# A change to a kernel

A Trainium2 kernel in raw Bass. Each change is traced through the code before it is run; then its result is given, and at the end why.

## The inputs

From the reference program:

~~~python
kernel_name = 'mk_perceiver_d1_seqx_r4_6d8b02'
~~~

The reference program's inputs, by name, type and shape:

~~~text
x: float32 [4, 256, 256]
ctx_768: float32 [4, 4096, 192]
L0_xattn_Wq: float32 [256, 256]
L0_xattn_bq: float32 [256]
L0_xattn_Wk: float32 [192, 256]
L0_xattn_bk: float32 [256]
L0_xattn_Wv: float32 [192, 256]
L0_xattn_bv: float32 [256]
L0_xattn_Wo: float32 [256, 256]
L0_xattn_bo: float32 [256]
L0_attn_Wk: float32 [256, 256]
L0_attn_Wq: float32 [256, 256]
L0_attn_Wv: float32 [256, 256]
L0_attn_Wo: float32 [256, 256]
L0_attn_bo: float32 [256]
L0_attn_kln_g: float32 [16]
L0_attn_kln_b: float32 [16]
L0_attn_qln_g: float32 [16]
L0_attn_qln_b: float32 [16]
L0_ffn_slot_init: float32 [64, 256]
L0_ffn_w1: float32 [512, 128]
L0_ffn_b1: float32 [128]
L0_ffn_w2: float32 [128, 64]
L0_ffn_b2: float32 [64]
L0_ffn_tau: float32 [1]
L0_ffn_Wih: float32 [768, 256]
L0_ffn_Whh: float32 [768, 256]
L0_ffn_bih: float32 [768]
L0_ffn_bhh: float32 [768]
L0_ffn_wq: float32 [256, 64]
L0_ffn_bq: float32 [64]
L0_ffn_wk: float32 [256, 64]
L0_ffn_bk: float32 [64]
L0_ffn_wv: float32 [256, 256]
L0_ffn_bv: float32 [256]
L0_ffn_ln_g: float32 [256]
L0_ffn_ln_b: float32 [256]
L0_ffn_wvp: float32 [256, 256]
L0_ffn_bvp: float32 [256]
L0_ffn_wo: float32 [256, 256]
L0_ffn_bo: float32 [256]
~~~

## The kernel

This version passes the check below. Parts that the changes do not touch are left out, as marked.

~~~python
from contextlib import ExitStack
import concourse.bass as bass
from concourse import mybir
ALU = mybir.AluOpType
ACT = mybir.ActivationFunctionType
F32 = mybir.dt.float32
BF16 = mybir.dt.bfloat16
I32 = mybir.dt.int32
AX = mybir.AxisListType
P = 128
B, T, D = 4, 256, 256
S, C = 4096, 192
H = 16
DH = D // H
VW = DH + 1
NT = B * T // P
QT = T // P
C2 = C - P
# ... lines 19 to 24 stand in the diff
LD = 12
AHEAD = UQ + LD
NP = 11 * UQ + 48 + AHEAD
RB = 12
# ... lines 29 to 35 left out
def build(nc, a, out):
    with ExitStack() as ctx:
# ... lines 38 to 49 left out
        kps = psum("kps")
        banks.close()
        setA, setB = psum("setA", 4), psum("setB", 4)
        x_sb = sb("x_sb", [P, NT, D])
        xn = sb("xn", [P, NT, D])
# ... lines 55 to 60 left out
        prob = sb("prob", [P, 8, 512])
# ... lines 62 to 70 left out
        ctx4 = sb("ctx4", [P, 4, 2, CH])
        wk = sb("wk", [P, 2, D])
        wv = sb("wv", [P, 2, D])
# ... lines 74 to 76 left out
        bk2 = sb("bk2", [P, 2])
# ... lines 78 to 80 left out
        kres = kraw[:, 1536:2560].rearrange("p (n g t) -> p n g t", n=2, g=2)
# ... lines 82 to 85 left out
        def parts_of(c):
            if c >= KLEAD or c % 8 < 2:
                return kparts[:, c % 2, :, :, :]
            return kspare[:, c % 2, :, :, :] if c % 8 < 4 else kprob[:, c % 8 - 4, :, :, :]
# ... lines 90 to 111 left out
        identb = sb("identb", [P, P], BF16)
        shrow = sb("shrow", [P, P], BF16)
        negclip = sb("negclip", [P, 1])
        epsc = sb("epsc", [P, 1])
        onescol = sb("onescol", [P, 1])
# ... lines 117 to 123 stand in the diff
        slotT = wqflat[:, 0:256].rearrange("p (c s) -> p c s", c=2)
        slots = wqflat[:, 256:512]
# ... lines 126 to 134 left out
        bias = {}
        at = 0
        for name, n in (("L0_ffn_b1", FH), ("L0_ffn_bq", QS), ("L0_ffn_bk", QS), ("L0_ffn_bv", D)):
            bias[name] = brow[0:1, at:at + n]
# ... lines 139 to 149 left out
        free_v = v_raw[:, 8704:16896]
        v2e = free_v[:, 0:2048].rearrange("p (t d) -> p t d", t=NT)
# ... lines 152 to 158 stand in the diff
        shT = low_vh[:, 1024:2048]
        sel = cflat[:, 1344:1600].bitcast(BF16).rearrange("p (r k) -> p r k", r=4)
# ... lines 161 to 170 left out
        gate_bias = xn[:, 0:6, :].rearrange("p t d -> p (t d)").rearrange("p (n w) -> p n w", n=2)
# ... lines 172 to 218 left out
        consts, rest_set, bqs_set = sem("consts"), sem("rest_set"), sem("bqs_set")
# ... lines 220 to 223 left out
        rows_set, ones_set, vcol_set = sem("rows_set"), sem("ones_set"), sem("vcol_set")
        ctx_in = [sem(f"ctx_in{n}") for n in range(4)]
        k_ps, k_1, k_r, k_2, k_3 = (sem(f"k_{n}") for n in ("ps", "1", "res", "2", "3"))
# ... lines 227 to 231 left out
        m_row, m_clip, m_1, m_res, m_2, m_3 = (sem(f"m_{n}") for n in ("row", "clip", "1", "res", "2", "3"))
# ... lines 233 to 246 left out
        v2_zero, a_ps, a_max, a_part, sel_set, shT_ps, shT_out, a_exp, p_used, o2_rc, o2_out = (
            sem(f"a_{n}") for n in ("zero", "ps", "max", "part", "sel", "shT_ps", "shT_out", "exp", "p_used",
# ... lines 249 to 267 left out
        def ctx_sem(c):
            for first, n, count in ((16, 0, 0), (12, 1, 64), (8, 0, 64), (4, 3, 32), (2, 2, 32), (1, 1, 32), (0, 0, 32)):
                if c >= first and c < 16:
# ... lines 271 to 277 stand in the diff
            if c < KLEAD:
                return (kscr_w + spare_w)[c % 8], 32 * (c // 8 + 1)
            return kscr_w[c % 2], 32 * (3 + (c - KLEAD) // 2 + 1)
        def fill(m):
# ... lines 282 to 284 left out
        def bank_of_max(n):
            return mxb[n % 2] if n < NP else (mxb[0], mxb[1], kps)[(n - NP) % 3]
        def block_in(n):
            return stacks_in[n % 4], 64 * (n // 4 + 1)
        def k_job(q, k):
            c = KLEAD + 4 * q + k // 2
            return c if k % 2 == 0 and c < NCH else None
        def v_job(q, k):
# ... lines 293 to 302 stand in the diff
                if parted(q, k) is not None:
                    parted_at[q, k] = len(parted_at)
        def parts_ready(q, k):
            return part_step, 7 + 6 * (parted_at[q, k] + 1)
        @block.sync
        def _(sp):
            early = v_raw[:, 0:8704].rearrange("p (c w) -> p c w", w=544)
            def load_early(first, end, n):
                sp.dma_start(early[:, first:end, 0:CH],
                             a["ctxT"][first:end, 0:P, :].rearrange("c p t -> p c t")).then_inc(ctx_in[n], 16)
                sp.dma_start(early[0:C2, first:end, CH:2 * CH],
                             a["ctxT"][first:end, P:C, :].rearrange("c p t -> p c t")).then_inc(ctx_in[n], 16)
# ... lines 315 to 322 left out
            def load_ctx(slot, c):
                sp.dma_start(ctx4[:, slot, 0, :], a["ctxT"][c, 0:P, :]).then_inc(ctx_in[slot], 16)
                sp.dma_start(ctx4[0:C2, slot, 1, :], a["ctxT"][c, P:C, :]).then_inc(ctx_in[slot], 16)
            def load_parted(slot, c):
                sp.dma_start(ctx4[:, slot, 0, :], a["ctxT"][c, 0:P, :]).then_inc(ctx_in[slot], 16)
                for half in (slice(0, C2), slice(C2, P)):
                    sp.dma_start(ctx4[half, slot, 1, :], a["ctxT"][c, P:C, :]).then_inc(ctx_in[slot], 16)
            def write_k(c):
                sp.wait_ge(k_3, c + 1)
                for g in range(2):
                    sp.dma_start(kscr[g * P:(g + 1) * P, :, c * CH:(c + 1) * CH],
                                 parts_of(c)[:, g, :, :]).then_inc(written(c)[0], 16)
# ... lines 335 to 342 left out
            def load_block(n):
                q, k = n // 8, n % 8
                b, r0 = q // 4, 64 * (q % 4)
                for c in (16 * b + 2 * k, 16 * b + 2 * k + 1):
                    sp.wait_ge(*written(c))
                src = kscr[r0:r0 + 64, :, b * S + k * 512:b * S + (k + 1) * 512]
                cols = slice(n % RB * 512, n % RB * 512 + 512)
                done = block_in(n)[0]
# ... lines 351 to 356 left out
            def load_q(q):
                b, r0, to = q // 4, 64 * (q % 4), 4 * (q % 3)
                cols = slice(b * T, (b + 1) * T)
# ... lines 360 to 362 left out
                sp.dma_start(qst[0:48, to:to + 4, :],
                             qscr1[r0:r0 + 64, :, cols].rearrange("(j d) r t -> (d r) j t", j=4)).then_inc(qst_in, 16)
                for n, scr in enumerate((qscr2, qscr2, qscr3)):
                    sp.dma_start(qst[48 + 16 * n:64 + 16 * n, to:to + 4, :],
                                 scr[r0:r0 + 64, cols].rearrange("(j d) t -> d j t", j=4)).then_inc(qst_in, 16)
            sp.dma_start(wk[:, 0, :], a["L0_xattn_Wk"][0:P, :]).then_inc(w_in, 16)
            load_early(0, 1, 0)
            sp.dma_start(wk[0:C2, 1, :], a["L0_xattn_Wk"][P:C, :]).then_inc(w_in, 16)
            sp.dma_start(wk[C2:C2 + 1, 1, :], a["L0_xattn_bk"].rearrange("(o n) -> o n", o=1)).then_inc(w_in, 16)
# ... lines 372 to 387 left out
            for c in range(16, KLEAD):
                slot = late_slot[c]
                sp.wait_ge(ctx_in[slot], ctx_sem(c)[1] - 32)
                load_ctx(slot, c)
# ... lines 392 to 400 left out
            load_q(2)
            for n, name in enumerate(("L0_xattn_bo", "L0_attn_bo", "L0_ffn_bo")):
# ... lines 403 to 413 stand in the diff
                    if 8 * q + k + RB < 8 * NQ:
                        load_block(8 * q + k + RB)
                    if k == 0 and 3 <= q + 2 < NQ:
                        load_q(q + 2)
                    if k % 2 == 1 and k_job(q, k - 1) is not None:
# ... lines 419 to 425 stand in the diff
                        sp.wait_ge(v_ps, c + 1)
                        load_parted(2 + c % 2, c + 2)
# ... lines 428 to 445 left out
                    if q == 12 and k == 2:
                        for c in (NCH - 2, NCH - 1):
                            sp.wait_ge(*written(c))
                        for name, row in bias.items():
                            sp.dma_start(row, a[name].rearrange("(o n) -> o n", o=1)).then_inc(rows_in, 16)
# ... lines 451 to 464 left out
        def _(pool):
# ... lines 466 to 468 left out
            pool.affine_select(out=ident[:, :], in_=ident[:, :], compare_op=ALU.not_equal, fill=1.0, base=0,
                               pattern=[[-1, P]], channel_multiplier=1).then_inc(consts, 1)
            early = v_raw[:, 0:8704].rearrange("p (c w) -> p c w", w=544)
            pool.wait_ge(consts, 3)
            pool.memset(early[C2:C2 + 1, 3:16, CH:2 * CH], 1.0).then_inc(consts, 1)
            pool.wait_ge(consts, 4)
            pool.memset(ctx4[C2:C2 + 1, :, 1, :], 1.0).then_inc(consts, 1)
            pool.wait_ge(consts, 5)
            pool.memset(identb[:, :], 0.0).then_inc(consts, 1)
            pool.memset(negclip[:, :], -CLIP).then_inc(consts, 1)
            pool.wait_ge(consts, 7)
# ... lines 480 to 486 stand in the diff
                                   ALU.subtract).then_inc(k_3, 1)
            def q_split(b):
                cols = slice(b * T, (b + 1) * T)
                pool.wait_ge(q_full, 2 * (b + 1))
                pool.tensor_copy(q1[:, :, cols], q_sb[:, :, cols]).then_inc(q_1, 1)
                pool.wait_ge(q_1, b + 1)
                pool.tensor_tensor(qres[:, :, cols], q_sb[:, :, cols], q1[:, :, cols], ALU.subtract).then_inc(q_r1, 1)
                pool.wait_ge(q_r1, b + 1)
                pool.tensor_copy(q2[:, :, cols], qres[:, :, cols]).then_inc(q_2, 1)
                pool.wait_ge(q_2, b + 1)
                pool.tensor_tensor(q3[:, :, cols], qres[:, :, cols], q2[:, :, cols], ALU.subtract).then_inc(q_3, 1)
            def add_bias(k):
                pool.wait_ge(ln_xn, NT * (k + 1))
                for n in range(4):
                    xs = x_sb[:, 2 * n:2 * n + 2, :]
                    pool.tensor_tensor(xs, xs, bo[:, k, :].unsqueeze(1).to_broadcast([P, 2, D]),
                                       ALU.add).then_inc(x_bias, 1)
# ... lines 504 to 515 left out
            pool.tensor_tensor(w_raw[low_rows, :, :], w_raw[low_rows, :, :], w_p[low_rows, :, 0, :],
                               ALU.subtract).then_inc(part_step, 1)
            pool.wait_ge(part_step, 3)
            pool.tensor_tensor(w_raw[high_rows, :, :], w_raw[high_rows, :, :], w_p[high_rows, :, 1, :],
                               ALU.subtract).then_inc(part_step, 1)
# ... lines 521 to 525 left out
            pool.tensor_tensor(w_p[high_rows, :, 0, :], w_raw[high_rows, :, :], w_mid[high_rows, :, :],
                               ALU.subtract).then_inc(part_step, 1)
            pool.wait_ge(part_step, 7)
            def ctx_split(q, k):
                if k > 7:
                    q, k = q + 1, k - 8
                if q == NQ or parted(q, k) is None:
                    return
                c, m = parted(q, k), k % 2
                raw, to = ctx4[:, 2 * m + c % 2, 1, :], ctx_p[:, m, c % 2, :, :]
                before = 7 + 6 * parted_at[q, k]
                pool.wait_ge(*(v_ctx_sem(c) if m else k_ctx_sem(c)))
                pool.tensor_copy(to[:, 0, :], raw).then_inc(part_step, 1)
                pool.wait_ge(part_step, before + 1)
                pool.tensor_copy(to[low_rows, 1, :], raw[low_rows, :]).then_inc(part_step, 1)
                pool.wait_ge(part_step, before + 2)
                pool.tensor_tensor(raw, raw, to[:, 0, :], ALU.subtract).then_inc(part_step, 1)
                pool.wait_ge(part_step, before + 3)
                pool.tensor_copy(to[high_rows, 1, :], raw[high_rows, :]).then_inc(part_step, 1)
                pool.wait_ge(part_step, before + 4)
                pool.tensor_copy(to[low_rows, 2, :], raw[low_rows, :]).then_inc(part_step, 1)
                pool.wait_ge(part_step, before + 5)
                pool.tensor_tensor(to[high_rows, 2, :], raw[high_rows, :], to[high_rows, 1, :],
# ... lines 549 to 558 stand in the diff
            pool.memset(v4[:, 32:64, :, DH:VW], 1.0).then_inc(vcol_set, 1)
            def clip(n):
# ... lines 561 to 568 left out
                pool.tensor_tensor(p, p, bound, ALU.subtract).then_inc(clip_step, 1)
# ... lines 570 to 572 left out
                pool.tensor_tensor(p, p, bound, ALU.add).then_inc(clip_done, 1)
            for q in range(NQ):
                pool.wait_ge(flag_set, q + 1)
                clipping = pool.value_load(flag[0:1, 0:1])
                with pool.If(clipping != 0):
                    for t in range(UQ):
                        if t % 8 == 0:
                            ctx_split(q, t // 8 + 2)
                        clip(q * UQ + t)
                        if t % 16 == 14 and k_job(q, t // 16 * 2) is not None:
                            k_split(k_job(q, t // 16 * 2))
                with pool.Else():
                    pool.sem_inc(clip_step, 3 * UQ)
                    pool.sem_inc(clip_done, UQ)
                    for k in range(8):
                        ctx_split(q, k + 2)
                        if k % 2 == 0 and k_job(q, k) is not None:
                            k_split(k_job(q, k))
                if q == 0:
                    pool.wait_ge(bo_in, 48)
# ... lines 593 to 599 stand in the diff
                    pool.memset(causal, 0.0).then_inc(rest_set, 1)
                    pool.memset(halfones[:, :, :], 0.0).then_inc(rest_set, 1)
                    pool.memset(apart, 0.0).then_inc(rest_set, 1)
                    pool.wait_ge(rest_set, 6)
                    for n in range(2):
                        pool.memset(apart[n * SL:(n + 1) * SL, (1 - n) * SL:(2 - n) * SL], -1e30).then_inc(rest_set, 1)
                        pool.wait_ge(rest_set, 7 + n)
                    for e in range(2):
                        pool.memset(halfones[:, e, e * DH:(e + 1) * DH], 1.0).then_inc(rest_set, 1)
                    for n, (rep, width, base) in enumerate(((8, DH, 0), (4, 2 * DH, 0), (4, 2 * DH, DH))):
                        pool.affine_select(out=spread[:, n, :].rearrange("d (r c) -> d r c", r=rep),
# ... lines 611 to 621 stand in the diff
                            pool.wait_ge(sel_set, 1 + 3 * j + part)
                            pool.affine_select(out=sel, in_=sel, compare_op=ALU.not_equal, fill=1.0,
                                               base=-(32 * j + part), pattern=[[-3, 4], [0, P]],
                                               channel_multiplier=1).then_inc(sel_set, 1)
# ... lines 626 to 629 left out
            pool.wait_ge(xnT_ps, 8)
            pool.wait_ge(ln_xn, 2 * NT)
# ... lines 632 to 637 stand in the diff
            pool.tensor_tensor(lexp, lexp, lsum[:, :, 1:2].to_broadcast([P, NT, SL]), ALU.mult).then_inc(l_sum, 1)
        @block.scalar
        def _(act):
# ... lines 641 to 644 left out
            act.dma_start(wv[:, 0, :], a["L0_xattn_Wv"][0:P, :]).then_inc(wv_in, 16)
            act.dma_start(wv[0:C2, 1, :], a["L0_xattn_Wv"][P:C, :]).then_inc(wv_in, 16)
            def deviation(first, end):
                act.wait_ge(ln_ag, end)
                act.activation(rstd[:, first:end, 0], mv[:, first:end, 1], ACT.Sqrt, bias=epsc[:, :]).then_inc(ln_sq, 1)
# ... lines 650 to 653 left out
            def queries(b):
                act.wait_ge(bqs_set, 1)
                act.wait_ge(q_ps, b + 1)
                for g in range(2):
                    act.activation(q_sb[:, g, b * T:(b + 1) * T], misc[:, g * T:(g + 1) * T], ACT.Identity,
                                   bias=bqs[:, g:g + 1], scale=DH ** -0.5).then_inc(q_full, 1)
            def k_first(c):
# ... lines 661 to 674 stand in the diff
                    act.wait_ge(qscr_w, 256)
                if c >= 32:
# ... lines 677 to 684 left out
            def low_bound(q, pair):
                act.wait_ge(low_ps, 2 * q + pair + 1)
                wait(act, clip_done, UQ * q)
                act.activation(low[:, 2 * pair:2 * pair + 2, :], misc[:, :].rearrange("p (j t) -> p j t", j=2),
                               ACT.Exp, bias=negclip[:, :]).then_inc(low_set, 1)
# ... lines 690 to 694 left out
            def load_early(first, end, n):
                act.wait_ge(ctx_in[n], 32)
                act.dma_start(early[:, first:end, 0:CH],
                              a["ctxT"][first:end, 0:P, :].rearrange("c p t -> p c t")).then_inc(ctx_in[n], 16)
                act.dma_start(early[0:C2, first:end, CH:2 * CH],
                              a["ctxT"][first:end, P:C, :].rearrange("c p t -> p c t")).then_inc(ctx_in[n], 16)
            def load_first(n):
                act.wait_ge(*written(2 * n))
                act.wait_ge(*written(2 * n + 1))
                src = kscr[0:64, :, n * 512:(n + 1) * 512]
                cols = slice(n * 512, n * 512 + 512)
                done = block_in(n)[0]
                if n >= 4:
                    act.wait_ge(done, 64)
                act.dma_start(kst[0:48, :, cols], src.rearrange("(j d) r t -> (d r) j t", j=4)).then_inc(done, 16)
                for m, r in enumerate((0, 1, 0)):
                    act.dma_start(kst[48 + 16 * m:64 + 16 * m, :, cols],
                                  src[:, r:r + 1, :].rearrange("(j d) r t -> (d r) j t", j=4)).then_inc(done, 16)
# ... lines 713 to 760 left out
            for n in range(NU):
# ... lines 762 to 765 left out
                act.activation(exps(n), st[n % 3][:, :], ACT.Exp).then_inc(exp_done, 1)
                if t == 2:
                    low_bound(q, 0)
                if t == 4 and q > 0:
# ... lines 770 to 778 stand in the diff
                        v_copy(kps, c)
                if t == 60 and q + 1 < NQ:
# ... lines 781 to 783 left out
            def root(k, half):
                act.wait_ge(ln_ag, NT * k + half.stop)
                act.activation(rstd[:, half, 0], mv[:, half, 1], ACT.Sqrt, bias=epsc[:, :]).then_inc(ln_sq, 1)
# ... lines 787 to 801 left out
            def values_out(n):
                act.wait_ge(v2_ps, n + 1)
                act.wait_ge(v2_zero, 2)
# ... lines 805 to 824 left out
            for m in range(4):
                act.wait_ge(kqT_ps, 2 * m + 2)
                for e in range(2):
                    act.activation((qeT, qoT)[e][:, :, m * T:(m + 1) * T],
                                   (acc, kps, st[1], mxb[0])[m][:, :].rearrange("p (g t) -> p g t", g=2), ACT.Identity,
                                   bias=gbp[:, 1 + e, 1:2], scale=gbp[:, 1 + e, 0:1]).then_inc(qT_out, 1)
            act.wait_ge(sel_set, 14)
            def shift_turned(b):
                at = (setB[:, 0:2, 3 * P:4 * P], setA[:, 2:4, 3 * P:4 * P])[b // 3]
                act.wait_ge(a_max, 8 * b + 14) if b < 3 else act.wait_ge(shT_ps, 1)
                act.activation(shT[:, b * T:(b + 1) * T].rearrange("p (n q) -> p n q", n=2), at,
                               ACT.Copy).then_inc(shT_out, 1)
            for b in range(3):
# ... lines 838 to 846 stand in the diff
            root(2, slice(6, NT))
            for n in range(2):
# ... lines 849 to 851 left out
            for n in range(2):
                act.wait_ge(h_ps, n + 1)
                act.activation(hT[:, n * 512:(n + 1) * 512], (mxb[1], acc)[n][:, :], ACT.Gelu,
                               bias=cvec[:, :]).then_inc(h_out, 1)
            act.wait_ge(l_sub, 1)
            act.activation(e8, e8, ACT.Exp).then_inc(l_exp, 1)
            act.wait_ge(l_sub, 2)
            act.activation(lexp, lsub, ACT.Exp).then_inc(l_exp, 1)
# ... lines 860 to 872 left out
            act.activation(att, att, ACT.Exp).then_inc(c_exp, 1)
            act.wait_ge(ln_ag, 3 * NT + 2)
            act.activation(rstd[:, 0:2, 0], mv[:, 0:2, 1], ACT.Sqrt, bias=epsc[:, :]).then_inc(ln_sq, 1)
# ... lines 876 to 879 left out
        def _(dve):
            early = v_raw[:, 0:8704].rearrange("p (c w) -> p c w", w=544)
            dve.memset(early[C2:C2 + 1, 0:3, CH:2 * CH], 1.0).then_inc(rows_set, 1)
            dve.memset(kst[96:99, 0, 0:512], 1.0).then_inc(ones_set, 1)
            dve.memset(shrow[:, :], 0.0).then_inc(rows_set, 1)
# ... lines 885 to 901 stand in the diff
                for j in range(first, end):
                    dve.wait_ge(ln_st, j + 1)
                    dve.bn_aggr(mv[:, j, :], stats[:, j, :]).then_inc(ln_ag, 1)
            def norm_scale(first, end, n):
# ... lines 906 to 908 left out
                for j in range(first, end):
                    dve.tensor_scalar(xn[:, j, :], x_sb[:, j, :], mv[:, j, 0:1], rstd[:, j, 1:2],
                                      ALU.subtract, ALU.mult).then_inc(ln_xn, 1)
# ... lines 912 to 925 left out
            def shift_step(q, t):
# ... lines 927 to 938 left out
                elif t == 55:
                    dve.wait_ge(m_1, q + 1)
                    dve.scalar_tensor_tensor(sres[:, :, :], shift[:, :, :], -1.0, sparts[:, :, :, 0],
                                             ALU.mult, ALU.subtract).then_inc(m_res, 1)
# ... lines 943 to 974 left out
            done = misc[:, 0:T].rearrange("p (n j d) -> p n j d", n=QT, j=4)
# ... lines 976 to 1008 left out
            for m in range(AHEAD):
# ... lines 1010 to 1013 left out
                if m % 2 == 0 and 4 <= m < 16:
                    j = m // 2
                    dve.wait_ge(ln_rc, 2)
                    dve.tensor_scalar(xn[:, j, :], x_sb[:, j, :], mv[:, j, 0:1], rstd[:, j, 1:2],
                                      ALU.subtract, ALU.mult).then_inc(ln_xn, 1)
# ... lines 1019 to 1025 left out
            def add_norm(k, banks):
                def add(n):
# ... lines 1028 to 1030 left out
                    dve.tensor_tensor(xs, xs, banks[n][:, :], ALU.add).then_inc(x_new, 1)
# ... lines 1032 to 1038 left out
            add = add_norm(0, (mxb[0], mxb[1], kps, acc))
            def turned_out(n):
# ... lines 1041 to 1044 left out
                for c in range(2):
                    done = dve.tensor_scalar(xnT[:, c, n * T:(n + 1) * T],
                                             (mxb[0], mxb[1], kps, mxb[1])[n][:, c * T:(c + 1) * T], bv2[:, c:c + 1],
                                             None, ALU.add)
                done.then_inc(xnT_dve, 1)
            def scale(first, end):
                for j in range(first, end):
                    dve.tensor_scalar(xn[:, j, :], x_sb[:, j, :], mv[:, j, 0:1], rstd[:, j, 1:2],
                                      ALU.subtract, ALU.mult).then_inc(ln_xn, 1)
            for n in range(NU):
# ... lines 1055 to 1060 left out
                    dve.tensor_scalar(flag[0:1, :], flagf[0:1, :], NEAR, None, ALU.is_gt).then_inc(flag_set, 1)
                if t == 10 and q > 0:
# ... lines 1063 to 1071 stand in the diff
                elif t == 2:
                    slot_constants()
                elif t == 4:
                    centre_weights()
                elif t == 8:
# ... lines 1077 to 1080 left out
                elif t == 16:
                    dve.wait_ge(rows_in, 16 * (len(bias) + 2))
                    dve.wait_ge(g_pre_ps, 1)
                    dve.tensor_tensor(gpre[0], mxb[1][:, :], gate_bias[:, 0, 0:2 * D], ALU.add).then_inc(g_pre_out, 1)
                    dve.wait_ge(g_pre_out, 1)
                    dve.tensor_tensor(gpre[0], gpre[0], gate_bias[:, 1, 0:2 * D], ALU.add).then_inc(g_pre_out, 1)
                elif t == 18:
                    turned_out(0)
                elif t == 20:
                    dve.wait_ge(g_pre_ps, 2)
                    dve.tensor_copy(gpre[1][:, 0:D], gate_bias[:, 0, 2 * D:3 * D]).then_inc(g_pre_out, 1)
                    dve.tensor_tensor(gpre[1][:, D:2 * D], kps[:, D:2 * D], gate_bias[:, 1, 2 * D:3 * D],
                                      ALU.add).then_inc(g_pre_out, 1)
# ... lines 1094 to 1149 left out
            def a_shift(b):
                tok = slice(2 * b, 2 * b + 2)
# ... lines 1152 to 1178 left out
            add = add_norm(1, (st[2], mxb[0], st[2], mxb[0]))
# ... lines 1180 to 1278 left out
        def _(pe):
            def quarters(to, weights, moving, start, stop):
# ... lines 1281 to 1341 left out
            def project_k(product, bank, chunk, g):
                for n in range(2):
                    rows = P if n == 0 else C2 + 1
                    mm = product(bank[:, g * CH:(g + 1) * CH], wk[0:rows, n, g * P:(g + 1) * P], chunk[0:rows, n, :],
                                 n == 0, n == 1)
                if g == 1:
# ... lines 1348 to 1354 stand in the diff
                    mm.then_inc(v_ps, 1)
            def parted_k(c, g):
                to = kps[:, g * CH:(g + 1) * CH]
# ... lines 1358 to 1365 stand in the diff
                for i in range(3):
                    mm = quarters(to, ctx_p[:, 1, c % 2, i, tok], w_p[:, 1, min(i, 1), :], False, i == 2)
                if t == 1:
                    mm.then_inc(v_ps, 1)
            def early_k(c, g):
                if g == 0:
                    pe.wait_ge(*ctx_sem(c))
                    wait(pe, k_r, c - 1)
                project_k(whole, bank_of_k(c), ctx_of(c), g)
# ... lines 1375 to 1379 left out
            def max_unit(product, n):
# ... lines 1381 to 1383 left out
                if n % 8 == 0:
                    pe.wait_ge(*block_in(n // 8))
# ... lines 1386 to 1392 stand in the diff
            def score_unit(n):
                q, t = n // UQ, n % UQ
# ... lines 1395 to 1398 left out
                for h in range(2):
                    at = (8 * q + s // 2) % RB * 512 + (2 * s + h) % 4 * P
                    mm = quarters(st[n % 3][:, h * T:(h + 1) * T], kst[0:99, j, at:at + P],
# ... lines 1402 to 1424 left out
            def values(q, k):
# ... lines 1426 to 1430 left out
                if k == 0:
                    wait(pe, acc_out, q)
                    if q == 0:
                        pe.wait_ge(k_r, KLEAD)
                for n in range(2 * k, 2 * k + 2):
                    for j in range(4):
                        h = 4 * (q % 4) + j
                        mm = pe.matmul(acc[32 * j:32 * j + VW, 0:T], v4[:, q // 4 % 2 * 32 + n, h, :],
                                       exps(UQ * q + 4 * (n // 2) + j)[:, n % 2 * T:(n % 2 + 1) * T],
                                       start=(n == 0), stop=(n == 31), skip_group_check=True)
                mm.then_inc(pv_done, 1)
            def finish(q):
# ... lines 1443 to 1445 left out
                for qt in range(QT):
                    mm = quarters(misc[:, qt * P:(qt + 1) * P], accs[:, qt * P:(qt + 1) * P], ident[:, :], True, True)
                mm.then_inc(fin_ps, 1)
            def slot_products(t):
                whh = wt["ffn_WhhT"]
# ... lines 1451 to 1457 stand in the diff
                    for c in range(2):
                        pe.matmul(mxb[0][:, 8:9], wt["L0_ffn_w1"][:, 2 + c, :], smean[:, 1, c:c + 1], start=(c == 0),
                                  stop=False)
                    pe.matmul(mxb[0][:, 8:9], bias["L0_ffn_b1"], ones[0:1, 0:1], start=False, stop=True)
# ... lines 1462 to 1465 left out
                elif t in (8, 12):
# ... lines 1467 to 1481 left out
            pe.wait_ge(rows_set, 4)
# ... lines 1483 to 1491 left out
            for c in range(2, 6):
                for g in range(2):
# ... lines 1494 to 1499 stand in the diff
                max_unit(whole, n)
                f = fill(n)
                if f is None:
                    pass
                elif f < 30:
# ... lines 1505 to 1508 left out
                elif f < 42 and f % 4 == 2:
                    turn_early((f - 30) // 4 + 1)
                elif f < 42 and f % 4 == 1:
# ... lines 1512 to 1524 left out
            pe.wait_ge(v_out, VLEAD)
            pe.wait_ge(xnT_act, 2)
            pe.wait_ge(xnT_dve, 2)
            for n in range(NU):
# ... lines 1529 to 1531 left out
                if n + AHEAD < NU:
                    max_unit(quarters, n + AHEAD)
# ... lines 1534 to 1541 left out
                if t % 8 in (0, 4):
                    g = t % 8 // 4
                    c = k_job(q, k)
# ... lines 1545 to 1565 stand in the diff
                if t == 62 and q + 1 < NQ:
                    turn_shift(q + 1, 1)
                if q == NQ - 1:
# ... lines 1569 to 1571 left out
            def keep_busy(n, bank):
                for _ in range(n):
                    pe.matmul(bank[:, :], identb[:, :], shT[:, 0:512], start=True, stop=True)
            four = (mxb[1], acc, misc, kps)
# ... lines 1576 to 1620 left out
            def a_scores(n):
# ... lines 1622 to 1624 left out
                tok = b * T
# ... lines 1626 to 1630 left out
                for qt in range(QT):
                    for j in range(4):
                        row = slice(32 * j, 32 * j + 32)
                        pe.matmul(bank[:, j, qt * P:(2 * qt + 1) * P], q[row, g, tok + qt * P:tok + (qt + 1) * P],
                                  kT[row, g, tok:tok + (qt + 1) * P], start=(qt == 0), stop=False,
                                  skip_group_check=True)
                if n in (6, 10, 14):
# ... lines 1638 to 1644 stand in the diff
                for qt in range(QT):
                    tr = pe.matmul(bank[:, qt, 3 * P:4 * P], aparts[:, 2 * b + qt, :], identb[:, :],
                                   start=(b == 3), stop=True, skip_group_check=True)
                if b == 3:
                    tr.then_inc(shT_ps, 1)
            def a_shifted(n):
                b, r = n // 4, n % 4
                g, e = r // 2, r % 2
                tok = b * T
                q = (qeT, qoT)[e]
                pe.wait_ge(shT_out, 4 if b == 3 else 3)
                if n > 0:
                    pe.wait_ge(a_exp, n)
                for kt in range(QT):
                    cols = slice(kt * T, kt * T + T - kt * P)
                    for j in range(4):
                        row = slice(32 * j, 32 * j + 32)
                        pe.matmul(setB[:, j, cols], kT[row, g, tok + kt * P:tok + (kt + 1) * P],
                                  q[row, g, tok + kt * P:tok + T], start=(kt == 0), stop=False, skip_group_check=True)
                for kt in range(QT):
# ... lines 1665 to 1681 stand in the diff
                    for kt in range(QT):
                        for j in range(4):
                            h = 8 * g + 2 * j
# ... lines 1685 to 1691 stand in the diff
            pe.wait_ge(kT_out, 2)
            pe.wait_ge(qT_out, 4)
# ... lines 1694 to 1702 left out
            def own_out(b):
                pe.wait_ge(o2_out, 2 * b + 2)
                if b >= 2:
                    pe.wait_ge(x_new, 4 + b - 1)
                for j in range(2):
                    t = 2 * b + j
                    for c in range(2):
# ... lines 1710 to 1721 stand in the diff
            keep_busy(3, acc)
            for half in range(2):
# ... lines 1724 to 1795 left out
            for r in range(2):
                pe.matmul(mxb[0][:, r * P:(r + 1) * P], identb[:, :], apart, start=(r == 0), stop=False,
                          skip_group_check=True)
# ... lines 1799 to 1808 left out
            for r in range(2):
                pe.matmul(kps[:, r * D:(r + 1) * D], ones[0:1, 0:P], bias["L0_ffn_bv"], start=(r == 0), stop=False,
                          skip_group_check=True)
# ... lines 1812 to 1818 left out
            for r in range(2):
                mm = pe.matmul(kps[:, r * D:(r + 1) * D], attT[:, r, :], vs4[:, r, :], start=False, stop=True,
                               skip_group_check=True)
# ... lines 1822 to 1874 left out
~~~

## The check

Each version is built for the chip and then run in the instruction-level simulator with its race detector on. The run must end, and the outputs must be finite and agree with the reference within bounds. A version can fail by a data race, a semaphore race, a deadlock, NaN or inf, wrong values, a read of memory that it has not written, or a refusal by the build. The simulator fills memory that was never written with NaN and refuses most reads of bytes that still belong to an earlier tile.

## Change 1, to the kernel above

~~~diff
--- before.py
+++ after.py
@@ -19,6 +19,7 @@
 CH = 256
 NCH = B * S // CH
 KLEAD, VLEAD = 20, 17
+KPART, VPART = 22, 19
 NQ = B * H // 4
 UQ = 64
 NU = NQ * UQ
@@ -117,7 +118,7 @@
         cflat = ctx4[:, :, :, :].rearrange("p a n t -> p (a n t)")
         ones = cflat[0:1, 0:512]
         spread = cflat[0:DH, 512:896].rearrange("p (n q) -> p n q", n=3)
-        causal = cflat[:, 896:1280].bitcast(BF16).rearrange("p (m n q) -> p m n q", m=2, n=3)
+        causal = cflat[:, 896:1088].bitcast(BF16).rearrange("p (n q) -> p n q", n=3)
         apart = cflat[:, 1280:1344].bitcast(BF16)
         brow = kraw[0:1, 0:2368]
         wqflat = wq[:, :, :].rearrange("p c n -> p (c n)")
@@ -152,7 +153,9 @@
         v2o = o_sb[:, :, :, :].rearrange("p b q d -> p (b q) d")
         kqc = free_v[:, 2048:6144].rearrange("p (t h d) -> p t h d", t=NT, d=DH)
         ffn_v = free_v[:, 6144:8192]
-        pexp = prob[:, :, :].rearrange("p n q -> p (n q)")[:, 0:3072].rearrange("p (n j q) -> p n j q", n=2, j=4)
+        pexp2 = prob[:, :, :].rearrange("p n q -> p (n q)")[:, 0:3072].rearrange("p (n j q) -> p n j q", n=2, j=4)
+        pexp = (pexp2[:, 0, :, :], pexp2[:, 1, :, :],
+                xn[:, 0:6, :].rearrange("p t d -> p (t d)").rearrange("p (j q) -> p j q", j=4))
         free_k = kst[:, :, :].rearrange("p a s -> p (a s)").bitcast(F32)
         low_vh = free_k[:, 8192:9472].bitcast(BF16)
         aparts = low_vh[:, 0:1024].rearrange("p (t c) -> p t c", t=NT)
@@ -271,7 +274,7 @@
                     return ctx_in[n], count
             return ctx_in[late_slot[c]], (96, 96, 64, 64)[late_slot[c]]
         def k_ctx_sem(c):
-            return ctx_in[c % 2], 96 + 48 * ((c - KLEAD) // 2 + 1)
+            return ctx_in[c % 2], 96 + 32 + 48 * ((c - KLEAD) // 2)
         def v_ctx_sem(c):
             return ctx_in[2 + c % 2], 64 + 48 * ((c - 19) // 2 + 1 if c % 2 else (c - 18) // 2)
         def written(c):
@@ -293,10 +296,10 @@
             c = VLEAD + 4 * q + k // 2
             return c if k % 2 == 1 and c < NCH else None
         def parted(q, k):
-            if k % 2 == 0:
-                return k_job(q, k)
-            c = v_job(q, k)
-            return c if c is not None and c >= VLEAD + 2 else None
+            c = v_job(q, k) if k % 2 else k_job(q, k)
+            return c if c is not None and c >= (VPART if k % 2 else KPART) else None
+        def k_steps(c):
+            return c if c <= KPART else 2 * c - KPART
         parted_at = {}
         for q in range(NQ):
             for k in range(8):
@@ -403,11 +406,11 @@
                 sp.dma_start(bo[:, n, :], a[name].rearrange("(o n) -> o n", o=1).to_broadcast([P, D])).then_inc(bo_in, 16)
             sp.wait_ge(v_ps, VLEAD)
             sp.wait_ge(k_ps, 17)
-            load_parted(0, KLEAD)
+            load_ctx(0, KLEAD)
             for c in range(16, KLEAD):
                 write_k(c)
             sp.wait_ge(k_ps, KLEAD)
-            load_parted(1, KLEAD + 1)
+            load_ctx(1, KLEAD + 1)
             for q in range(NQ):
                 for k in range(8):
                     sp.wait_ge(st_ps, UQ * q + 8 * k + 8)
@@ -419,7 +422,7 @@
                         write_k(k_job(q, k - 1))
                     c = k_job(q, k)
                     if c is not None and c + 2 < NCH:
-                        sp.wait_ge(k_ps, c + 1)
+                        sp.wait_ge(k_ps, k_steps(c + 1))
                         load_parted(c % 2, c + 2)
                     c = v_job(q, k)
                     if c is not None and c + 2 < NCH:
@@ -480,7 +483,7 @@
             pool.affine_select(out=identb[:, :], in_=identb[:, :], compare_op=ALU.not_equal, fill=1.0, base=0,
                                pattern=[[-1, P]], channel_multiplier=1).then_inc(consts, 1)
             def k_split(c):
-                pool.wait_ge(k_r, c + 1)
+                pool.wait_ge(k_r, k_steps(c + 1))
                 pool.tensor_copy(parts_of(c)[:, :, 1, :], kres[:, c % 2, :, :]).then_inc(k_2, 1)
                 pool.wait_ge(k_2, c + 1)
                 pool.tensor_tensor(parts_of(c)[:, :, 2, :], kres[:, c % 2, :, :], parts_of(c)[:, :, 1, :],
@@ -549,10 +552,7 @@
                                    ALU.subtract).then_inc(part_step, 1)
                 pool.wait_ge(part_step, before + 6)
             for c in range(16, KLEAD):
-                if c == 18:
-                    ctx_split(0, 0)
                 k_split(c)
-            ctx_split(0, 1)
             pool.wait_ge(v_ps, VLEAD)
             pool.memset(v4[:, 0:32, :, DH:VW], 1.0).then_inc(vcol_set, 1)
             pool.wait_ge(qscr_w, 256)
@@ -593,7 +593,7 @@
                     add_bias(0)
                 if q == 12:
                     pool.wait_ge(v_ps, NCH)
-                    pool.wait_ge(k_ps, NCH)
+                    pool.wait_ge(k_ps, k_steps(NCH))
                     pool.memset(ones, 1.0).then_inc(rest_set, 1)
                     pool.memset(onescol[:, :], 1.0).then_inc(rest_set, 1)
                     pool.memset(spread, 0.0).then_inc(rest_set, 1)
@@ -611,11 +611,9 @@
                                            in_=spread[:, n, :].rearrange("d (r c) -> d r c", r=rep),
                                            compare_op=ALU.not_equal, fill=1.0, base=base, pattern=[[0, rep], [-1, width]],
                                            channel_multiplier=1).then_inc(rest_set, 1)
-                    for m, sign in enumerate((1, -1)):
-                        for n in (0, 2):
-                            pool.affine_select(out=causal[:, m, n, :], in_=causal[:, m, n, :], compare_op=ALU.is_ge,
-                                               fill=-1e30, base=0, pattern=[[-sign, P]],
-                                               channel_multiplier=sign).then_inc(rest_set, 1)
+                    for n in (0, 2):
+                        pool.affine_select(out=causal[:, n, :], in_=causal[:, n, :], compare_op=ALU.is_ge, fill=-1e30,
+                                           base=0, pattern=[[-1, P]], channel_multiplier=1).then_inc(rest_set, 1)
                     pool.memset(sel, 0.0).then_inc(sel_set, 1)
                     for j in range(4):
                         for part in range(3):
@@ -632,6 +630,12 @@
             pool.memset(v2e, 0.0).then_inc(v2_zero, 1)
             pool.memset(v2o, 0.0).then_inc(v2_zero, 1)
             add_bias(1)
+            for n in range(16):
+                pool.wait_ge(a_exp, n + 1)
+                for m in (0, 2):
+                    later = pexp[n % 3][:, :, m * P:(m + 1) * P]
+                    pool.affine_select(out=later, in_=later, compare_op=ALU.is_ge, fill=0.0, base=0,
+                                       pattern=[[0, 4], [1, P]], channel_multiplier=-1).then_inc(v2_zero, 1)
             add_bias(2)
             pool.wait_ge(l_sum, 2)
             pool.wait_ge(l_exp, 2)
@@ -661,14 +665,14 @@
                 act.wait_ge(k_ps, c + 1)
                 if c >= 8:
                     act.wait_ge(*written(c - 8 if c < KLEAD else c - 4 if c < KLEAD + 2 else c - 2))
-                if c >= KLEAD:
-                    for g in range(2):
-                        done = act.activation(parts_of(c)[:, g, 0, :], kps[:, g * CH:(g + 1) * CH], ACT.Identity,
-                                              bias=bk2[:, g:g + 1])
-                    done.then_inc(k_1, 1)
-                    return
                 act.activation(parts_of(c)[:, :, 0, :], bank_of_k(c)[:, :].rearrange("p (g t) -> p g t", g=2),
                                ACT.Copy).then_inc(k_1, 1)
+            def k_first_half(c, g):
+                act.wait_ge(k_ps, k_steps(c) + g + 1)
+                if g == 0:
+                    act.wait_ge(*written(c - 2))
+                act.activation(parts_of(c)[:, g, 0, :], kps[:, g * CH:(g + 1) * CH], ACT.Identity,
+                               bias=bk2[:, g:g + 1]).then_inc(k_1, 1)
             def v_copy(bank, c):
                 act.wait_ge(v_ps, c + 1)
                 if c == 18:
@@ -770,9 +774,13 @@
                     save_acc(q - 1)
                 if t == 6:
                     low_bound(q, 1)
+                if t % 8 in (1, 5):
+                    c = k_job(q, t // 8)
+                    if c is not None and c >= KPART:
+                        k_first_half(c, t % 8 // 4)
                 if t % 8 == 5:
                     c = k_job(q, t // 8)
-                    if c is not None:
+                    if c is not None and c < KPART:
                         k_first(c)
                     c = v_job(q, t // 8)
                     if c is not None:
@@ -838,9 +846,9 @@
                 shift_turned(b)
             for n in range(16):
                 act.wait_ge(a_ps, 16 + n + 1)
-                if n >= 2:
-                    act.wait_ge(p_used, n - 1)
-                act.activation(pexp[:, n % 2, :, :], setB[:, :, 0:3 * P], ACT.Exp).then_inc(a_exp, 1)
+                if n >= 3:
+                    act.wait_ge(p_used, n - 2)
+                act.activation(pexp[n % 3], setB[:, :, 0:3 * P], ACT.Exp).then_inc(a_exp, 1)
                 if n == 0:
                     shift_turned(3)
             root(2, slice(0, 6))
@@ -885,17 +893,18 @@
             dve.memset(spad[:, :, :, :], 0.0).then_inc(rows_set, 1)
             dve.wait_ge(rows_set, 3)
             dve.memset(shrow[96:99, :], 1.0).then_inc(rows_set, 1)
+            dve.memset(wv[C2:C2 + 1, 1, :], 0.0).then_inc(rows_set, 1)
             def k_rest(c):
                 dve.wait_ge(k_1, c + 1)
                 wait(dve, k_3, c - 1)
-                if c >= KLEAD:
-                    for g in range(2):
-                        done = dve.scalar_tensor_tensor(kres[:, c % 2, g, :], kps[:, g * CH:(g + 1) * CH], bk2[:, g:g + 1],
-                                                        parts_of(c)[:, g, 0, :], ALU.add, ALU.subtract)
-                    done.then_inc(k_r, 1)
-                    return
                 dve.tensor_tensor(kres[:, c % 2, :, :], bank_of_k(c)[:, :].rearrange("p (g t) -> p g t", g=2),
                                   parts_of(c)[:, :, 0, :], ALU.subtract).then_inc(k_r, 1)
+            def k_rest_half(c, g):
+                dve.wait_ge(k_1, k_steps(c) + g + 1)
+                if g == 0:
+                    dve.wait_ge(k_3, c - 1)
+                dve.scalar_tensor_tensor(kres[:, c % 2, g, :], kps[:, g * CH:(g + 1) * CH], bk2[:, g:g + 1],
+                                         parts_of(c)[:, g, 0, :], ALU.add, ALU.subtract).then_inc(k_r, 1)
             def norm_part(first, end):
                 for j in range(first, end):
                     dve.bn_stats(stats[:, j, :], x_sb[:, j, :]).then_inc(ln_st, 1)
@@ -1063,9 +1072,13 @@
                     take_sums(q - 1)
                 if t == 12 and q > 0:
                     normalise(q - 1)
+                if t % 8 in (2, 6):
+                    c = k_job(q, t // 8)
+                    if c is not None and c >= KPART:
+                        k_rest_half(c, t % 8 // 4)
                 if t % 8 == 6:
                     c = k_job(q, t // 8)
-                    if c is not None:
+                    if c is not None and c < KPART:
                         k_rest(c)
                 if q + 1 < NQ:
                     shift_step(q + 1, t)
@@ -1348,7 +1361,7 @@
                     mm.then_inc(k_ps, 1)
             def project_v(product, bank, chunk, t):
                 for n in range(2):
-                    rows = P if n == 0 else C2
+                    rows = P if n == 0 else C2 + 1
                     mm = product(bank[:, t * D:(t + 1) * D], chunk[0:rows, n, t * P:(t + 1) * P], wv[0:rows, n, :],
                                  n == 0, n == 1)
                 if t == 1:
@@ -1358,8 +1371,7 @@
                 quarters(to, wk[:, 0, g * P:(g + 1) * P], ctx4[:, c % 2, 0, :], True, False)
                 for i in range(3):
                     mm = quarters(to, w_p[:, 0, min(i, 1), g * P:(g + 1) * P], ctx_p[:, 0, c % 2, i, :], False, i == 2)
-                if g == 1:
-                    mm.then_inc(k_ps, 1)
+                mm.then_inc(k_ps, 1)
             def parted_v(c, t):
                 to, tok = kps[:, t * D:(t + 1) * D], slice(t * P, (t + 1) * P)
                 quarters(to, ctx4[:, 2 + c % 2, 0, tok], wv[:, 0, :], True, False)
@@ -1386,7 +1398,7 @@
                 wait(pe, max_red, n - 1 if n < NP + 2 else n - 2)
                 if n == NP + 2:
                     pe.wait_ge(v_out, NCH)
-                    pe.wait_ge(k_r, NCH)
+                    pe.wait_ge(k_r, k_steps(NCH))
                 j, qt, at = m % 8 // 2, m % 2, n // 8 % RB * 512
                 product(bank_of_max(n)[:, :], qst[0:96, 4 * (q % 3) + j, qt * P:(qt + 1) * P],
                         kst[0:96, j, at:at + 512], True, True).then_inc(max_ps, 1)
@@ -1451,7 +1463,7 @@
                 if t == 4:
                     pe.wait_ge(late_in, 16 * len(wt))
                     pe.wait_ge(rows_in, 16 * len(bias))
-                    pe.wait_ge(rest_set, 17)
+                    pe.wait_ge(rest_set, 15)
                     pe.wait_ge(small_in, 16 * 13)
                     pe.wait_ge(sm_out, 2)
                     pe.wait_ge(max_red, NU)
@@ -1494,6 +1506,7 @@
                     early_k(c, g)
                 if c == 3:
                     pe.wait_ge(wv_in, 16 * 2)
+                    pe.wait_ge(rows_set, 5)
                 for g in range(2 if c > 2 else 0):
                     early_v(c - 3, g)
             for n in range(AHEAD):
@@ -1545,21 +1558,31 @@
                     if c is not None:
                         if g == 0:
                             pe.wait_ge(*k_ctx_sem(c))
-                            pe.wait_ge(*parts_ready(q, k))
-                            pe.wait_ge(k_r, c)
+                            pe.wait_ge(k_r, k_steps(c))
                             pe.wait_ge(v_out, VLEAD + 4 * q + k // 2)
-                        parted_k(c, g)
+                        if c < KPART:
+                            project_k(quarters, kps, ctx4[:, c % 2, :, :], g)
+                        else:
+                            if g == 0:
+                                pe.wait_ge(*parts_ready(q, k))
+                            parted_k(c, g)
                     c = v_job(q, k)
                     if c is not None:
                         if g == 0:
                             pe.wait_ge(*v_ctx_sem(c))
-                            if parted(q, k) is not None:
-                                pe.wait_ge(*parts_ready(q, k))
-                            pe.wait_ge(k_r, min(KLEAD + 4 * q + k // 2 + 1, NCH))
                             pe.wait_ge(v_out, c)
-                        if parted(q, k) is None:
+                        before = KLEAD + 4 * q + k // 2
+                        if before >= NCH:
+                            pe.wait_ge(k_r, k_steps(NCH))
+                        elif g == 0 and before >= KPART:
+                            pe.wait_ge(k_r, k_steps(before) + 1)
+                        else:
+                            pe.wait_ge(k_r, k_steps(before + 1))
+                        if c < VPART:
                             project_v(quarters, kps, ctx4[:, 2 + c % 2, :, :], g)
                         else:
+                            if g == 0:
+                                pe.wait_ge(*parts_ready(q, k))
                             parted_v(c, g)
                 if t == 59 and q + 1 < NQ:
                     turn_shift(q + 1, 0)
@@ -1638,7 +1661,7 @@
                     a_turn(b - 1, bank[:, 0:2, :])
                 for j in range(4):
                     mm = pe.matmul(bank[:, j, 0:3 * P].rearrange("p (n q) -> p n q", q=P)[:, 0:3:2, :], identb[:, :],
-                                   causal[:, 0, 0:3:2, :], start=False, stop=True, skip_group_check=True)
+                                   causal[:, 0:3:2, :], start=False, stop=True, skip_group_check=True)
                 mm.then_inc(a_ps, 1)
             def a_turn(b, bank):
                 pe.wait_ge(a_part, 4 * b + 4)
@@ -1665,17 +1688,14 @@
                     cols = slice(kt * T, kt * T + T - kt * P)
                     for j in range(4):
                         row = slice(32 * j, 32 * j + 32)
-                        pe.matmul(setB[:, j, cols], sel[row, r, :], shT[row, tok + kt * P:tok + T],
-                                  start=False, stop=False, skip_group_check=True)
-                for j in range(4):
-                    mm = pe.matmul(setB[:, j, 0:3 * P].rearrange("p (n q) -> p n q", q=P)[:, 0:3:2, :], identb[:, :],
-                                   causal[:, 1, 0:3:2, :], start=False, stop=True, skip_group_check=True)
+                        mm = pe.matmul(setB[:, j, cols], sel[row, r, :], shT[row, tok + kt * P:tok + T],
+                                       start=False, stop=True, skip_group_check=True)
                 mm.then_inc(a_ps, 1)
             def a_values(n):
                 b, r = n // 4, n % 4
                 g, e = r // 2, r % 2
                 u = n // 2
-                pe.wait_ge(a_exp, n + 1)
+                pe.wait_ge(v2_zero, 2 + 2 * n + 2)
                 if e == 0 and u >= 2:
                     pe.wait_ge(o2_out, u - 1)
                 for which in range(2):
@@ -1685,7 +1705,7 @@
                             seen = (v2e, v2o)[e][:, 2 * b + kt, h * DH:(h + 2) * DH]
                             mm = pe.matmul(setA[32 * j:32 * j + 32, u % 2, which * T + kt * P:(which + 1) * T],
                                            halfones[:, e, :] if which else seen,
-                                           pexp[:, n % 2, j, kt * T:kt * T + T - kt * P],
+                                           pexp[n % 3][:, j, kt * T:kt * T + T - kt * P],
                                            start=(which == 0 and e == 0 and kt == 0), stop=(e == 1 and kt == 1),
                                            skip_group_check=True)
                 mm.then_inc(p_used, 1)
@@ -1710,12 +1730,13 @@
                         mm = pe.matmul((st[2], mxb[0])[b % 2][:, j * D:(j + 1) * D], xnT[:, c, t * P:(t + 1) * P],
                                        wt["attn_WoT"][:, c, :], start=(c == 0), stop=(c == 1))
                 mm.then_inc(out_ps, 1)
-            for n in range(16):
+            for n in range(17):
                 if n + 1 < 16:
                     a_shifted(n + 1)
-                a_values(n)
-                if n in (5, 9, 13):
-                    own_out(n // 4 - 1)
+                if n > 0:
+                    a_values(n - 1)
+                if n - 1 in (5, 9, 13):
+                    own_out((n - 1) // 4 - 1)
             pe.wait_ge(a_exp, 16)
             keep_busy(6, acc)
             own_out(3)
~~~

### Trace

1. Hunks in order.
 - New `KPART, VPART = 22, 19`. `causal` is halved to one mask, 192 fp32 words. `pexp` becomes three buffers, the third in `xn[:, 0:6, :]`.
 - `k_ctx_sem`, `parted` and a new `k_steps`. SP loads chunks 20 and 21 with `load_ctx` and waits on `k_steps(c + 1)`.
 - Pool: `k_split` wait, two `ctx_split` calls dropped, mask count, sixteen pairs of `affine_select` on `pexp`.
 - ACT and DVE: K evacuated from `kps` in halves from chunk 22. Exp rotates over three buffers.
 - DVE zeroes `wv[64,1,:]`. PE: `project_v` takes 65 rows, `parted_k` increments per half, waits are recounted, the second causal matmul goes, and `a_values` trails by one more unit.

2. Context semaphores. Slot 0 stands at 96; `load_ctx(0, 20)` adds 32, giving 128 = `k_ctx_sem(20)`. Chunk 22 through `load_parted` adds 48, giving 176 = 96+32+48. Slot 1 does the same for 21 and 23. The last even chunk, 62, gives 128+48·21, one `load_parted` each for 22..62. The counts agree.

3. Does row 64 hold ones for chunks 20 and 21? Pool wrote `ctx4[C2:C2 + 1, :, 1, :]` to 1.0, and `load_ctx` writes only rows 0:64 of that half. The dropped `ctx_split(0, 0)` was the subtraction in place. So `project_k` with 65 rows adds `bk` from `wk[64,1,:]`, and `k_first` needs no bias. The definition of `bank_of_k` for 20 and 21 is left out, so its agreement with `kps` cannot be checked here.

4. V with 65 rows. `wv[64,1,:]` is zeroed with the fifth `rows_set` increment, and PE waits for 5 before `early_v(0)`. The early row 64 is already read by `early_k`. Chunks 17 and 18 sit in slots 3 and 2, whose row 64 stays 1.0. Ones times zero adds nothing.

5. `parted_at`. Order: (0,4) is chunk 22, index 0; (0,5) is V chunk 19, index 1. Pool reaches them at k=2 and k=3 through `ctx_split(q, k + 2)`, starting at `part_step` 7 and 13, in both branches of the If. `ctx_split(0, 1)` was already empty because V chunk 17 is not parted.

6. K counts. `k_steps(22)=22`, `k_steps(23)=24`, `k_steps(64)=106`. Chunk 21 raises `k_ps` to 22; chunk 22 raises it to 23 and 24; chunk 63 ends at 106. `k_1` and `k_r` follow. `k_split(22)` waits for `k_r` 24, both halves. `k_first_half(22,0)` waits for `written(20)`, the previous owner of the same `kparts` slot. `k_rest_half` waits for `k_3 >= c - 1`, which frees `kres[c % 2]`. Byte ownership holds.

7. Attention masks. Zero fill keeps q−k ≥ 0, on columns 0:128 and 256:384, the two diagonal blocks. `rest_set` loses two selects, 17 to 15, as PE now waits. `v2_zero` reaches 2, then 4 after unit 0; `a_values(0)` waits for 4 and unit 15 for 34. Exp 3 waits for `p_used` 1, released by `a_values(0)`, which PE issues after `a_shifted(2)`; that one needs only `a_exp` 2. The last trip, n=16, runs `a_values(15)`. No cycle appears.

8. Third buffer over `xn[:, 0:6, :]`. It is last read by `a_values(14)`. The later normalisation writes `xn` after root(2), and `own_out(2)` is issued before `a_values(14)`. The DVE order that would separate them is left out, so this stays undecided.

9. Can the halves of `kps` collide as a bank? `kps` is 512 fp32 wide, one 2 KiB bank. At t=0 of an even k, PE writes columns 0:256 and increments `k_ps`. ACT at t=1 runs `k_first_half(c, 0)`, reading `kps[:, 0:256]`, and DVE at t=2 reads the same columns. At t=4 PE runs `parted_k(c, 1)` into columns 256:512. The new code waits on `k_r` only under `if g == 0`; for g=1 it calls `parted_k` directly.
 Before the change nobody could read `kps` between the halves, since `k_ps` rose only after g=1. That protection went with the `if g == 1` guard.

10. Is that pair ordered another way? At t=4 the printed `wait(pe, max_red, n - 1 ...)` covers units only through m−2. If DVE reduces one unit per trip at the same offset, that is the reduction of trip t=2, while `k_rest_half` comes after that trip's step. Three `st` banks would require exp of t=1, and `k_first_half` follows that exp in ACT's stream. The opening lines of `score_unit` are left out; no printed line places either reader before the write.

11. The same gap recurs at t=8. V's first half writes `kps[:, 0:256]` and waits only for `k_r >= k_steps(before) + 1`, the first K half. For chunk 22 that is 23, while ACT and DVE may still read columns 256:512 for the 24th step. ACT's half 1 read waits only for `k_ps`, so it is unordered against DVE's half 0 read too. The Trainium skill (PSUM page) says a PE write against an ACT or DVE access, and even ACT against DVE reads, in one bank and quadrant collides at disjoint columns, and that guarding must be by bank. All 128 partitions are used, so quadrants do not separate them.

12. Does other code respect this rule? `shift_turned(b)` waits for `a_max >= 8 * b + 14`, a DVE count, before ACT reads separate columns of `setB`. The old V wait demanded `k_r` for the whole chunk. The new half-bank waits depart from both.

13. Weighing. Counts, loads, masks and buffer rotation close. The unordered PE write beside ACT and DVE reads of the `kps` bank, first at chunk 22 in q=0, remains open on every schedule as a missing order. The forecast is a PSUM bank conflict reported as a data race. The doubt is whether the detector judges by bank or by bytes; by bytes alone the halves are disjoint and the version would likely run clean.

Verdict before the run: it fails with a data race (chance of passing: 42 in 100).

### Result

The version failed with a data race.

~~~text
PsumBankConflict: PSUM bank conflict (core 0): PE WRITE(kps) and the earlier Activation READ(kps) both use PSUM bank 7, partitions 0-31, and nothing orders them: the earlier instruction is Activation instruction #136 and engine PE is only synchronized with Activation instructions through #135.
Prior Instruction I-14190 : ACT Activation wait:S[k_written0]>=128 out=[dt.bfloat16@kraw_set:[[5120, 128], [1, 256]]] in=[dt.float32@kps_set:[[512, 128], [1, 256]], dt.float32@bk2_set:[[2, 128], [1, 1]], 1, 0] func=ActivationFunctionType.Identity  update:S[k_1]++1
Current Instruction I-21563 :  PE Matmult out=[dt.float32@kps_set+256:[[512, 32], [1, 256]]] in=[dt.float32@ctx4_set:[[2048, 128], [1, 256]], dt.float32@wk_set+128:[[512, 128], [1, 32]]] start_tensor_calc=True stop_tensor_calc=False tile_size=(128, 32) tile_position=(0, 0) 
~~~

## Why change 1 failed

Another version passed the same check. Against the failing version:

~~~diff
--- before.py
+++ after.py
@@ -1565,6 +1565,8 @@
                         else:
                             if g == 0:
                                 pe.wait_ge(*parts_ready(q, k))
+                            else:
+                                pe.wait_ge(k_r, k_steps(c) + 1)
                             parted_k(c, g)
                     c = v_job(q, k)
                     if c is not None:
@@ -1574,8 +1576,6 @@
                         before = KLEAD + 4 * q + k // 2
                         if before >= NCH:
                             pe.wait_ge(k_r, k_steps(NCH))
-                        elif g == 0 and before >= KPART:
-                            pe.wait_ge(k_r, k_steps(before) + 1)
                         else:
                             pe.wait_ge(k_r, k_steps(before + 1))
                         if c < VPART:
~~~

The message pairs two halves of one K chunk. `k_written0>=128` is `written(20)`, so the Activation is `k_first_half(22, 0)`, reading `kps` columns 0:256. The matmul writes `kps_set+256`, which is `parted_k(22, 1)`.

The change drops the `if g == 1` guard, so `k_ps` rises to 23 after the first half. That releases ACT, then DVE, while PE goes on to the second half. PE's waits on `k_ctx_sem`, `k_r`, `v_out` and `parts_ready` stand under `if g == 0`, so g=1 waits for neither reader. The columns are disjoint, but `kps` is one bank.

The repair's `else: pe.wait_ge(k_r, k_steps(c) + 1)` asks for 23. DVE posts that after its half-0 read, which itself waited for `k_1` 23, so one wait orders both readers. This is a cure.

The second hunk makes V's first half wait for `k_r` 24 instead of 23. The removed wait left V's write to columns 0:256 beside the readers of K's second half. That pair is likely a second conflict, not run alone.

The deciding rule is the Trainium skill's PSUM page: a TensorE write and a ScalarE or VectorE access to one bank and quadrant collide even at disjoint columns. Colliding reads can return wrong data, so on a chip the results could be wrong if the two overlap in time.

The trace in hindsight. The forecast was right. Step 9 decided it, finding that g=1 "calls `parted_k` directly"; step 10 rested partly on the left-out opening of `score_unit`. "Synchronized through #135" against reader #136 settles that, and step 13's doubt whether the detector judges by bank.

Step 11 has one false phrase: V's first half "waits only for" the first K half. At g=0 it also waits on `v_ctx_sem(c)`, `v_out` and `parts_ready`. None of these follows K's second-half readers: `v_out` 19 covers V copies through chunk 18, and `part_step` 19 counts Pool splits. Its finding stands, and the passing version lacks it.

Step 8's left-out DVE order for the `xn` buffer is unchanged in the version that passed.

To carry over. When the evacuation of one PSUM bank is split into halves, each with its own increment, check that every later PE write into that bank waits for the last ACT or DVE access already released there, even at disjoint columns.
